# Fixed PSUM and weight-split tiles in place of rotating pool slots, one rescale per pair across both PSUM banks, and a longer lag before the third product

A Trainium2 kernel in Tile, reviewed for correctness before it was run.

## The reference

~~~python
import numpy as np
import jax
import jax.numpy as jnp
def _softmax(x, axis=-1):
    return jax.nn.softmax(x, axis=axis)
def _gelu(x):
    return jax.nn.gelu(x, approximate=True)
def _silu(x):
    return jax.nn.silu(x)
def _sigmoid(x):
    return jax.nn.sigmoid(x)
def _layernorm(x, axis=-1, eps=1e-5):
    m = jnp.mean(x, axis=axis, keepdims=True)
    v = jnp.var(x, axis=axis, keepdims=True)
    return (x - m) / jnp.sqrt(v + eps)
def _scatter_add(tgt, idx, src, axis=0):
    return tgt.at[idx].add(src)
def _segment_sum(src, seg, n):
    return jax.ops.segment_sum(src, seg, n)
kernel_name = 'mk_rec_standalone_d1_rec_d1349f'
def setup_inputs(seed: int = 0):
    np.random.seed(seed)
    _w = jnp.asarray
    def _rec_inputs():
        import jax
        import jax.numpy as jnp
        _rk = jax.random.key(seed)
        r_inputs = 7.22013e-05 + 1.00017 * jax.random.normal(jax.random.fold_in(_rk, 1), (1024, 32, 128), jnp.float32)
        return r_inputs
    r_inputs = _rec_inputs()
    def _L0_rec_setup():
        import jax, jax.numpy as jnp
        import numpy as np
        import itertools
        FIELD_SIZE = 32
        EMBED_SIZE = 128
        _pairs = np.array(list(itertools.combinations(range(FIELD_SIZE), 2)), dtype=np.int32)
        I_IDX = jnp.asarray(_pairs[:, 0])
        J_IDX = jnp.asarray(_pairs[:, 1])
        key = jax.random.key(seed)
        k1, k2 = jax.random.split(key)
        B = 2048
        P = FIELD_SIZE * (FIELD_SIZE - 1) // 2
        inputs = jax.random.normal(k1, (B, FIELD_SIZE, EMBED_SIZE), dtype=jnp.float32)
        W = jax.random.normal(k2, (P, EMBED_SIZE, EMBED_SIZE), dtype=jnp.float32) * (1.0 / np.sqrt(EMBED_SIZE))
        return {'inputs': inputs, 'W': W}
    _L0_rec_all = _L0_rec_setup()
    _L0_rec_in = {k: v for k, v in _L0_rec_all.items() if k in ('W', )}
    del _L0_rec_all
    return {
        "r_inputs": r_inputs,
        "L0_rec_W": _L0_rec_in["W"],
    }
def reference(r_inputs, L0_rec_W):
    import jax
    import jax.numpy as jnp
    def _L0_rec_ref(inputs, W):
        import jax, jax.numpy as jnp
        import numpy as np
        import itertools
        FIELD_SIZE = 32
        EMBED_SIZE = 128
        _pairs = np.array(list(itertools.combinations(range(FIELD_SIZE), 2)), dtype=np.int32)
        I_IDX = jnp.asarray(_pairs[:, 0])
        J_IDX = jnp.asarray(_pairs[:, 1])
        v_i = inputs[:, I_IDX, :]
        v_j = inputs[:, J_IDX, :]
        transformed = jnp.einsum('bpd,ped->bpe', v_i, W)
        return transformed * v_j
    y = _L0_rec_ref(r_inputs, L0_rec_W)
    return y
~~~

## The kernel before

This version passed the check below.

~~~python
from contextlib import ExitStack
import concourse.bass as bass
import concourse.tile as tile
from concourse import mybir
from concourse._compat import with_exitstack
F32 = mybir.dt.float32
F32R = mybir.dt.float32r
ALU = mybir.AluOpType
P = 128
NF = 32
NQ = NF * (NF - 1) // 2
BT = 1024
HB = 512
WC = 2
WL = 8
OG = 4
EPS = 2.0**-12
NATIVE = 5
SHARED = 26
XDLAG = 10
LAG = 3
SPREAD = 18
PB = 4
WB = 3
WLEAD = 12
XAFTER = 54
WRING = 12
XLEAD = 5
XG = 4
NE = 14
ROWS = 8 * NE
WAPART = tuple(range(12, 62, 2))
BACK = 3
XAT = (313, 219, 141, 52)
OWAIT = 20
XSTEP = 6
SLAG = 2
HALF = range(72, 81)
PB = 4
def _pairs():
    return [(i, j) for i in range(NF - 2, -1, -1) for j in range(i + 1, NF)]
@with_exitstack
def kernel_body(
    ctx: ExitStack,
    tc: tile.TileContext,
    xt: bass.AP,
    wt: bass.AP,
    out: bass.AP,
):
    nc = tc.nc
    pairs = _pairs()
    nchunk = NQ // WC
    xpool = ctx.enter_context(tc.tile_pool(name="x", bufs=1))
    spool = ctx.enter_context(tc.tile_pool(name="xs", bufs=2))
    rpool = ctx.enter_context(tc.tile_pool(name="wr", bufs=WB))
    wpool = ctx.enter_context(tc.tile_pool(name="ws", bufs=4))
    opool = ctx.enter_context(tc.tile_pool(name="o", bufs=1))
    ppool = ctx.enter_context(tc.tile_pool(name="ps", bufs=PB, space=bass.MemoryType.PSUM))
    x_sb = {}
    def load_x(f, pieces=1, eng=None):
        if f == 0:
            t = rpool.tile([P, WL, P], F32, tag="w", name="x_0").rearrange("p q e -> p (q e)")
        else:
            t = xpool.tile([P, BT], F32, tag=f"x{f}", name=f"x_{f}")
        s = BT // pieces
        for k in range(pieces):
            (eng or nc.sync).dma_start(out=t[:, k * s : (k + 1) * s], in_=xt[f, :, k * s : (k + 1) * s])
        x_sb[f] = t
    w_raw = {}
    mark = xpool.tile([32, 16], F32, tag="mark", name="mark")
    def move_on(k):
        nc.gpsimd.dma_start(out=mark[: 2 * k], in_=xt[0, : 2 * k, :16].rearrange("(b a) n -> a b n", a=k))
    def load_apart(dst, src):
        nc.gpsimd.dma_start(out=dst[:ROWS], in_=src[:ROWS].rearrange("(b a) m n -> a b m n", a=NE))
        nc.sync.dma_start(out=dst[ROWS:], in_=src[ROWS:])
    group = {}
    def load_group(k, m):
        if m == XG - 1:
            group[k] = xpool.tile([P, XG, BT], F32, tag=f"g{k}", name=f"x_g{k}")
        f = XG * k + 1 + m
        x_sb[f] = group[k][:, m, :]
        nc.sync.dma_start(out=x_sb[f], in_=xt[f])
    def load_w(c, splits=(0, WL), eng=nc.sync):
        w_raw[c] = rpool.tile([P, WL, P], F32, tag="w", name=f"w_{c}")
        if c in WAPART:
            load_apart(w_raw[c], wt[c])
            return
        for a, b in zip(splits, splits[1:]):
            eng.dma_start(out=w_raw[c][:, a:b, :], in_=wt[c, :, a:b, :])
    scaled, taken, halved = {}, {}, {}
    def apart(inst, other, reason="the halves of a pair lie in two banks"):
        if other is not None:
            tc.declare_no_dep(inst.ins, other.ins, reason=reason)
    w_s, spent = {}, []
    def split_w(c, u):
        k = c * WC % WL
        raw = w_raw[c * WC // WL][:, k : k + WC, :].rearrange("p q e -> p (q e)")
        h, l, d = [wpool.tile([P, WC * P], F32R, tag=t, name=f"{t}_{c}") for t in ("wh", "wl", "wd")]
        halved[c] = nc.scalar.mul(h, raw, 1.0 - 2.0**-13)
        apart(halved[c], halved.get(c - 4), "one engine writes both, in order")
        nc.gpsimd.tensor_tensor(l, raw, h.bitcast(F32), ALU.subtract)
        nc.gpsimd.tensor_scalar(d, h.bitcast(F32), EPS, 1.0, ALU.mult, ALU.mult)
        nc.gpsimd.tensor_tensor(d, l.bitcast(F32), d.bitcast(F32), ALU.subtract)
        w_s[c] = (h, l, d)
        if (c + 1) * WC % WL == 0:
            spent.append(c * WC // WL)
    x_s = {}
    later = []
    def split_x(f, a, u):
        if a == 0:
            x_s[f] = [spool.tile([P, BT], F32R, tag=t, name=f"{t}_{f}") for t in ("xh", "xl", "xd")]
        s = slice(a, a + HB)
        h, l, d = [t[:, s] for t in x_s[f]]
        nc.scalar.mul(h, x_sb[f][:, s], 1.0 - 2.0**-13)
        nc.gpsimd.tensor_tensor(l, x_sb[f][:, s], h.bitcast(F32), ALU.subtract)
        nc.gpsimd.tensor_scalar(l, l.bitcast(F32), 1.0 / EPS, 1.0, ALU.mult, ALU.mult)
        if f == 0 and a > 0:
            spent.append("x")
        if f > NF - 2 - NATIVE - SHARED:
            later.append((min(u + XDLAG, 2 * first_q[f] + LAG - 1), d, h.bitcast(F32), l.bitcast(F32)))
        else:
            nc.gpsimd.tensor_tensor(d, h.bitcast(F32), l.bitcast(F32), ALU.subtract)
    nq0 = NATIVE * (NATIVE + 1) // 2
    c0 = nq0 // WC
    first_q = {i: q for q, (i, j) in reversed(list(enumerate(pairs)))}
    todo = []
    for c in range(c0, nchunk):
        todo.append(((c - 3) * WC + 1, max(c * WC, nq0), lambda u, c=c: split_w(c, u)))
    for i in range(NF - 2 - NATIVE, -1, -1):
        for a in range(0, BT, HB):
            at = first_q[i + 1] + 1 if i < NF - 3 - NATIVE else 2
            if 0 < i < SPREAD:
                at += (NF - 2 - i) * (2 + 3 * (a > 0)) // 10
            todo.append((at, first_q[i], lambda u, i=i, a=a: split_x(i, a, u)))
    todo.sort(key=lambda t: t[1])
    load_w(0, (0, 1, WL), nc.sync)
    load_x(NF - 2, pieces=2, eng=nc.scalar)
    load_x(NF - 1, pieces=2, eng=nc.scalar)
    load_x(NF - 3)
    load_x(NF - 4)
    load_w(1, eng=nc.sync)
    for f in range(NF - 5, NF - 4 - XLEAD, -1):
        load_x(f)
    load_w(2, eng=nc.sync)
    w_at = {}
    for c in range(WB, -(-NQ // WL)):
        free = (c - WB + 1) * WL if (c - WB) * WL < nq0 else 0
        if c < WRING:
            w_at[max(c * WL - 3 * WC + 1 - WLEAD, free)] = c
    back = []
    last = NQ // WL
    ring = [*range(WRING - WB, XAFTER + 1), "x", *range(XAFTER + 1, last)]
    ngroup = NF // XG // 2
    group_at = {q + XSTEP * (XG - 1 - m): (k, m) for k, q in enumerate(XAT) for m in range(XG)}
    assert all(q + 5 < first_q[XG * k + m + 2] for q, (k, m) in group_at.items())
    until = {f"g{k}": q - OWAIT for k, q in enumerate(XAT)}
    used = {t: n - 9 for n, t in enumerate(("s0", "s1", "s2", *sorted(until, reverse=True)))}
    kept = {}
    def out_tile(g):
        t = min((t for t in used if (g + 1) * OG <= until.get(t, NQ + OG)), key=used.get)
        used[t] = g
        if t in until:
            return xpool.tile([P, OG, BT], F32, tag=t, name=f"ot_{g}")
        if not HALF[0] < g <= HALF[-1]:
            kept[t] = opool.tile([P, OG, BT], F32, tag=t, name=f"ot_{g}")
        return kept[t]
    ctx.enter_context(tc.manual_schedule())
    po, ots, stores = {}, {}, []
    def first(u):
        q, h = divmod(u, 2)
        i, c = pairs[q][0], q // WC
        r = slice(q % WC * P, (q % WC + 1) * P)
        s = slice(h * HB, (h + 1) * HB)
        if h == 0:
            po[q] = ppool.tile([P, BT], F32, tag="po", name=f"po_{q}")
        if q < nq0:
            nc.tensor.matmul(po[q][:, s], w_raw[q // WL][:, q % WL, :], x_sb[i][:, s], start=True, stop=True)
        else:
            for t in (0, 1):
                m = nc.tensor.matmul(po[q][:, s], w_s[c][t][:, r], x_s[i][t][:, s], start=t == 0, stop=t == 1)
                apart(m, scaled.get(u - 1) if h else None)
            scaled[u] = nc.scalar.mul(po[q][:, s], po[q][:, s], 1.0 + EPS)
            apart(scaled[u], taken.get(q - PB), "TensorE's products, which this waits for, have waited for it")
    def second(u):
        q, h = divmod(u, 2)
        i, j = pairs[q]
        r = slice(q % WC * P, (q % WC + 1) * P)
        s = slice(h * HB, (h + 1) * HB)
        if q >= nq0:
            m = nc.tensor.matmul(
                po[q][:, s], w_s[q // WC][2][:, r], x_s[i][2][:, s], start=False, stop=True, skip_group_check=True
            )
            apart(m, scaled[u ^ 1])
        g, k = divmod(q, OG)
        if k == 0 and h == 0:
            ots[g] = out_tile(g)
        if q >= NQ - 2:
            nc.vector.tensor_tensor(ots[g][:, k, s], po[q][:, s], x_sb[j][:, s], ALU.mult)
        elif h == 1:
            taken[q] = nc.vector.tensor_tensor(ots[g][:, k, :], po.pop(q), x_sb[j], ALU.mult)
            if HALF[0] < g <= HALF[-1]:
                apart(taken[q], taken.get(q - 3 * OG), "one engine writes both, in order")
        if q >= NQ - 2:
            stores.append((u + SLAG, out[g, :, k, s], ots[g][:, k, s]))
        elif g == 0 or q >= NQ - OG:
            if h == 1:
                stores.append((u + SLAG, out[g, :, k], ots[g][:, k]))
        elif g in HALF:
            if k % 2 == 1 and h == 1:
                stores.append((u + SLAG, out[g, :, k - 1 : k + 1], ots[g][:, k - 1 : k + 1]))
        elif k == OG - 1 and h == 1:
            stores.append((u + SLAG, out[g], ots[g]))
    for u in range(2 * NQ + LAG + SLAG):
        q = u // 2
        if u < 2 * NQ:
            i, j = pairs[q]
            if u % 2 == 0 and j == i + 1 and XG * ngroup < i - 2 - XLEAD:
                load_x(i - 2 - XLEAD)
            first(u)
            if u == 2 * nq0:
                move_on(5)
            if u % 2 == 0 and q in group_at:
                load_group(*group_at[q])
            if u % 2 == 1 and q in w_at:
                load_w(w_at[q])
            if u % 2 == 0 and q in back:
                move_on(16 - NE if max(w_raw) < WAPART[-1] else 13)
        if LAG <= u < 2 * NQ + LAG:
            second(u - LAG)
        while stores and stores[0][0] <= u - LAG:
            nc.scalar.dma_start(*stores.pop(0)[1:])
        if u % 2 == 1:
            ready = [t for t in todo if t[0] <= q]
            if ready:
                ready[0][2](u)
                todo.remove(ready[0])
        if ring[WB:] and ring[0] in spent:
            ring.pop(0)
            c = ring[WB - 1]
            if c == "x":
                load_x(0)
            else:
                load_w(c)
            if c in WAPART:
                back.append(q + BACK)
        while later and later[0][0] <= u:
            nc.vector.tensor_tensor(*later.pop(0)[1:], ALU.subtract)
    assert not todo and not later and not stores
def kernel(**inputs):
    import numpy as _np
    import concourse.bacc as _bacc
    from concourse.bass_utils import run_bass_kernel_spmd as _run
    perm = _np.array([i * (2 * NF - 1 - i) // 2 + j - i - 1 for i, j in _pairs()])
    x = _np.asarray(inputs["r_inputs"])
    w = _np.asarray(inputs["L0_rec_W"])
    xt = _np.ascontiguousarray(x.transpose(1, 2, 0))
    wt = _np.ascontiguousarray(w[perm].reshape(NQ // WL, WL, P, P).transpose(0, 3, 1, 2))
    for c in WAPART:
        wt[c, :ROWS] = wt[c, :ROWS].reshape(NE, 8, WL, P).transpose(1, 0, 2, 3).reshape(ROWS, WL, P).copy()
    nc = _bacc.Bacc("TRN2", target_bir_lowering=False, num_devices=1, dynamic_dma_scratch_size=2048)
    arrays, args = {}, []
    for name, a in (("xt", xt), ("wt", wt)):
        arrays[f"in_{name}_dram"] = a
        args.append(nc.dram_tensor(f"in_{name}_dram", a.shape, mybir.dt.from_np(a.dtype), kind="ExternalInput").ap())
    args.append(nc.dram_tensor("out_0_dram", (-(-NQ // OG), P, OG, BT), F32, kind="ExternalOutput").ap())
    with tile.TileContext(nc) as tc:
        kernel_body(tc, *args)
    r = _run(nc, [arrays], core_ids=[0])
    got = r.results[0]["out_0_dram"]
    y = _np.empty((BT, NQ, P), _np.float32)
    y[:, perm, :] = got.transpose(3, 0, 2, 1).reshape(BT, -1, P)[:, :NQ]
    return y
~~~

## The change

From pair 15 on, the kernel forms each pair's product from split operands: two matmuls, a rescale by 1 + EPS in PSUM on ScalarE, a correcting third matmul, then a multiply by `x_sb[j]` on VectorE. This version allocates the four PSUM tiles and four sets of weight-split tiles once and reuses them by index, so ordering comes from the accesses to each tile rather than from slot releases. The two half-width rescales become one instruction over the whole pair. `LAG` grows from 3 to 4 to leave time for the rescale, and the direct VectorE-on-ScalarE wait is dropped because the third product already carries that order.

~~~diff
--- before.py
+++ after.py
@@ -17,9 +17,9 @@
 EPS = 2.0**-12
 NATIVE = 5
 SHARED = 26
 XDLAG = 10
-LAG = 3
+LAG = 4
 SPREAD = 18
 PB = 4
 WB = 3
 WLEAD = 12
@@ -52,11 +52,11 @@
     nchunk = NQ // WC
     xpool = ctx.enter_context(tc.tile_pool(name="x", bufs=1))
     spool = ctx.enter_context(tc.tile_pool(name="xs", bufs=2))
     rpool = ctx.enter_context(tc.tile_pool(name="wr", bufs=WB))
-    wpool = ctx.enter_context(tc.tile_pool(name="ws", bufs=4))
+    wpool = ctx.enter_context(tc.tile_pool(name="ws", bufs=1))
     opool = ctx.enter_context(tc.tile_pool(name="o", bufs=1))
-    ppool = ctx.enter_context(tc.tile_pool(name="ps", bufs=PB, space=bass.MemoryType.PSUM))
+    ppool = ctx.enter_context(tc.tile_pool(name="ps", bufs=1, space=bass.MemoryType.PSUM))
     x_sb = {}
     def load_x(f, pieces=1, eng=None):
         if f == 0:
             t = rpool.tile([P, WL, P], F32, tag="w", name="x_0").rearrange("p q e -> p (q e)")
@@ -87,16 +87,17 @@
             return
         for a, b in zip(splits, splits[1:]):
             eng.dma_start(out=w_raw[c][:, a:b, :], in_=wt[c, :, a:b, :])
     scaled, taken, halved = {}, {}, {}
-    def apart(inst, other, reason="the halves of a pair lie in two banks"):
+    def apart(inst, other, reason):
         if other is not None:
             tc.declare_no_dep(inst.ins, other.ins, reason=reason)
     w_s, spent = {}, []
+    w_t = [[wpool.tile([P, WC * P], F32R, tag=f"{t}{k}", name=f"{t}_{k}") for t in ("wh", "wl", "wd")] for k in range(4)]
     def split_w(c, u):
         k = c * WC % WL
         raw = w_raw[c * WC // WL][:, k : k + WC, :].rearrange("p q e -> p (q e)")
-        h, l, d = [wpool.tile([P, WC * P], F32R, tag=t, name=f"{t}_{c}") for t in ("wh", "wl", "wd")]
+        h, l, d = w_t[c % 4]
         halved[c] = nc.scalar.mul(h, raw, 1.0 - 2.0**-13)
         apart(halved[c], halved.get(c - 4), "one engine writes both, in order")
         nc.gpsimd.tensor_tensor(l, raw, h.bitcast(F32), ALU.subtract)
         nc.gpsimd.tensor_scalar(d, h.bitcast(F32), EPS, 1.0, ALU.mult, ALU.mult)
@@ -165,40 +166,41 @@
             kept[t] = opool.tile([P, OG, BT], F32, tag=t, name=f"ot_{g}")
         return kept[t]
     ctx.enter_context(tc.manual_schedule())
     po, ots, stores = {}, {}, []
+    po_t = [ppool.tile([P, BT], F32, tag=f"po{k}", name=f"po_{k}") for k in range(PB)]
     def first(u):
         q, h = divmod(u, 2)
         i, c = pairs[q][0], q // WC
         r = slice(q % WC * P, (q % WC + 1) * P)
         s = slice(h * HB, (h + 1) * HB)
         if h == 0:
-            po[q] = ppool.tile([P, BT], F32, tag="po", name=f"po_{q}")
+            po[q] = po_t[q % PB]
         if q < nq0:
             nc.tensor.matmul(po[q][:, s], w_raw[q // WL][:, q % WL, :], x_sb[i][:, s], start=True, stop=True)
         else:
             for t in (0, 1):
-                m = nc.tensor.matmul(po[q][:, s], w_s[c][t][:, r], x_s[i][t][:, s], start=t == 0, stop=t == 1)
-                apart(m, scaled.get(u - 1) if h else None)
-            scaled[u] = nc.scalar.mul(po[q][:, s], po[q][:, s], 1.0 + EPS)
-            apart(scaled[u], taken.get(q - PB), "TensorE's products, which this waits for, have waited for it")
+                nc.tensor.matmul(po[q][:, s], w_s[c][t][:, r], x_s[i][t][:, s], start=t == 0, stop=t == 1)
+            if h == 1:
+                scaled[q] = nc.scalar.mul(po[q], po[q], 1.0 + EPS)
+                apart(scaled[q], taken.get(q - PB), "TensorE's products, which this waits for, have waited for it")
     def second(u):
         q, h = divmod(u, 2)
         i, j = pairs[q]
         r = slice(q % WC * P, (q % WC + 1) * P)
         s = slice(h * HB, (h + 1) * HB)
         if q >= nq0:
-            m = nc.tensor.matmul(
+            nc.tensor.matmul(
                 po[q][:, s], w_s[q // WC][2][:, r], x_s[i][2][:, s], start=False, stop=True, skip_group_check=True
             )
-            apart(m, scaled[u ^ 1])
         g, k = divmod(q, OG)
         if k == 0 and h == 0:
             ots[g] = out_tile(g)
         if q >= NQ - 2:
             nc.vector.tensor_tensor(ots[g][:, k, s], po[q][:, s], x_sb[j][:, s], ALU.mult)
         elif h == 1:
             taken[q] = nc.vector.tensor_tensor(ots[g][:, k, :], po.pop(q), x_sb[j], ALU.mult)
+            apart(taken[q], scaled.get(q), "TensorE's product, which this waits for, has waited for it")
             if HALF[0] < g <= HALF[-1]:
                 apart(taken[q], taken.get(q - 3 * OG), "one engine writes both, in order")
         if q >= NQ - 2:
             stores.append((u + SLAG, out[g, :, k, s], ots[g][:, k, s]))
~~~

## The check

The check is the build for the chip, then a run in the instruction-level simulator with its race detector on. The run must end, and the outputs must be finite and agree with the reference within bounds. The ways it can end:

A. it passes
B. a data race: two accesses to the same memory (SBUF, PSUM or DRAM) that nothing orders, a PSUM bank conflict among them
C. a semaphore race: a wait that different increments can meet, or an increment or clear that is not ordered with a wait and can change what the wait sees
D. deadlock or hang: instructions wait on each other for ever, whether the build finds the cycle, the simulator stops, or the run times out
E. NaN or inf turns up in an output or on the way
F. wrong values: finite, but they differ from the reference by more than the check allows
G. a read of memory that was never written or still holds another tile's data, or an access out of bounds
H. the build refuses the kernel: no space, an operand or instruction that the hardware rules do not allow, or a check of the builder such as low-precision accumulation
I. the chip stops the program with an error

## The review, before the run

**Weight tiles `w_t[c % 4]` (least trusted).** Nothing now stops a split from being written in code before the last use of the set it overwrites, so the order of the code decides.
- The last reader of set c is the third matmul of pair 2c+1, half 1, which is `second(4c+3)`. With `LAG = 4` it is issued at u = 4c+7.
- `split_w(c+4)` becomes ready at q = (c+1)*2+1 = 2c+3. It runs only on odd u, so u = 4c+7 at the earliest.
- These meet on the same trip. In the loop body `second(u - LAG)` stands before the `ready[0][2](u)` block, so the read precedes the write and the write gets a write-after-read wait on TensorE. A lag of 5 would break this; 4 just fits.
- First reuse: c = 11 over c = 7. Pair 15 half 1 is read at u = 35, and the split comes at u = 35 or later, after it.

**`apart(halved[c], halved.get(c - 4), ...)`** drops only the ScalarE write-after-write edge. The waits on the GpSimd and TensorE readers of `h` remain, and those readers had themselves waited for the old write. Order is therefore kept transitively.

**Split x tiles (`spool`, two slots).** Field i takes the slot of field i+2. Let f = `first_q[i+1]`.
- The last read of field i+2 is `second(2f-1)`, at u = 2f+3.
- `split_x(i)` has `at` = f+1 or more, so u is at least 2f+3, again after `second` in the same trip. The release precedes the new first write, so there is no slot deadlock.
- Fields 25 and 24 may start from q = 2, on empty slots.
- The delayed `d` is written by u = `2 * first_q[f] + LAG - 1` = 2·first_q+3 at the latest. Its first reader comes at 2·first_q+4.

**PSUM tiles `po_t[q % PB]`.** Four tiles of 4 KiB fill the eight banks, the same as before.
- `taken[q]` is issued at u = 2q+5 and the next `start=True` matmul into the tile at u = 2q+8. That matmul waits for the VectorE read.
- `scaled[q]` is issued only at h == 1, after all four products, so both halves are written when it reads them. It waits on TensorE for both.
- Dropping `scaled[q]` against `taken[q-4]` is sound, because `scaled[q]` waits for matmuls that waited for that read.
- Dropping `taken[q]` against `scaled[q]` is sound. Both third matmuls write what ScalarE wrote and so wait for it, and `taken[q]` waits for both.
- Native pairs (q < 15) have no `scaled`, so `scaled.get(q)` is None and `apart` skips.
- The last two pairs are read by halves without any `apart`, so their waits stay complete.

**Bank conflicts.** ScalarE now covers two banks of one tile. TensorE's next products go to other tiles, and the third product of the same tile waits. Removing the old `apart` calls on the halves only adds order.

**Written-bits.** Each half has its own bank. The `start=True` matmul sets the bits, ScalarE leaves them alone, and the `start=False` third product accumulates. The Trainium skill's PSUM page says ScalarE writes neither set nor clear them.

**Space and rules.** `ws` holds 12 tags of 1 KiB, the same 12 KiB as before. A 1024-element fp32 ScalarE operand spans two adjacent banks; the one-bank limit applies to matmul outputs, and VectorE already reads the same span.

**Outputs and stores.** Stores move with `LAG`, and the loop bound `2 * NQ + LAG + SLAG` still drains the last. Output tiles sharing a tag with an x group end 20 pairs before that group's load, so one extra half-step does not matter.

**Python.** Every `apart` call passes a reason now that the default is gone. `scaled` is keyed by q everywhere it is read. Tags and names are distinct.

**Numerics.** The rescale is elementwise with the same factor, so widening it changes no value.

**Deadlock.** All waits point backward in the code order, including the tight reuses above.

Chances: A 89%, B 4%, C 1%, D 2%, E 0.5%, F 1.5%, G 0.5%, H 1%, I 0.5%.
Forecast: A.

## The result

The version passed the check. It also gave the right result on a Trainium2 chip.

## Which parts matter

Each of these was run through the same check:

- the change without its part at lines 56 to 91 (from `wpool = ctx.enter_context(tc.tile_pool(name="ws", bufs=4))`) of the kernel before: was refused by the build ("ValueError: Not enough space for pool "o" with 48 kb per partition, max_allocated=0 in MemoryType.SB. There was 13.78125 kb per partition left /   Pool allocated at kernel.py:57 /   line 269, in kernel: kernel_body(tc, *args)")

## Why

The version holds because every reuse of a fixed tile comes after the last use in code order, and the accesses themselves carry the waits. The race detector was on and reported nothing.

**Space: the point a run decides.** `w_t` has 4 sets of 3 tags, each tile `WC * P` fp32 values, or 1 KiB per partition. With `bufs=1` that is 12 KiB, the same as 3 tags with 4 slots before.

With the part at lines 56 to 91 left out, the 12 tags keep `bufs=4` and take 48 KiB, 36 KiB more. The build then refused pool "o", which needs 48 KiB (three 16 KiB tiles), with 13.78125 KiB left. Give back the 36 KiB and 49.78125 KiB is left, so the real version fits with under 2 KiB to spare. The refusal names SBUF only. Four PSUM tags of 4 KiB with `bufs=4` would ask for 64 KiB of a 16 KiB partition, but that was not run on its own.

**Weight sets: `h, l, d = w_t[c % 4]`.** The last reader of set c is the third matmul of pair 2c+1, half 1, which is `second(4c+3)` on trip u = 4c+7. `split_w(c+4)` may run from q = 2c+3, and only on odd u, so also from u = 4c+7.

In that trip `second(u - LAG)` stands above the `ready` block. The matmul reads the old `d`, and the GpSimd write then waits for it. The first reuse is exactly this tight. Split 11 becomes ready at q = 17, nothing else is waiting then, and it runs at u = 35, the trip of pair 15's last third product.

With `LAG = 5` that product would come at u = 36, after the overwrite, and would use set 11's `d`. The tile handle is the same object, so no slot wait would object. The correction would be wrong at roughly the size of EPS, and whether the check's bounds catch that is not run.

**PSUM: `po[q] = po_t[q % PB]`.** `taken[q]` is issued at u = 2q+5 and the next `start=True` product into the tile at u = 2q+8. The product therefore waits for VectorE's read. In code order, any lag up to 6 keeps this.

**Waits that were dropped.** Each has a substitute on the same bytes.
- `taken[q]` skips `scaled[q]`. Both third products write what the rescale wrote, so they wait for it, and `taken[q]` waits for both.
- `scaled[q]` skips `taken[q-4]`. The first products of pair q have waited for that read, and the rescale waits for those products.
- The old exemption of a third product from the other half's rescale had to go. One rescale now covers both banks, so an exempted third product could have run beside it. The exemption on the first products has nothing left to name, since no rescale is issued between the halves.

**Numbers.** The factor and the three products are unchanged, and each half keeps its own bank. The ScalarE rescale does not touch the written-bits, so `start=False` still accumulates.

**Not settled.** No run separates `LAG = 4` from the other edits, so whether lag 3 would pass here is open. No run removes a single `apart` call, so the need for each exemption is untested.

## On a chip

This version also gave the right result on a Trainium2 chip, so the simulator's pass is borne out there for the input that was run. The Trainium skill's PSUM page says two engines in one bank and quadrant at once raise an error and can return wrong data. That this cannot happen here rests on the chain of waits in the code. The chip result agrees with that chain, and nothing shown says how many times it was run.

## The review in hindsight

The forecast was right. The deciding step was the trip count for the weight sets: "These meet on the same trip. In the loop body `second(u - LAG)` stands before the `ready[0][2](u)` block". It turned a worrying reuse without slot releases into a plain write-after-read, and it tied the new lag to its limit.

The PSUM part was equally sound: each dropped wait was matched to the third products or the start products that carry it. The space line, "12 tags of 1 KiB, the same 12 KiB as before", is what the refused build bears out.

Two places were thinner than they could be. The space line did not set the 12 KiB against the rest of SBUF, where less than 2 KiB is spare after pool "o". The output tile line gave a margin in pairs without working it out. The last store from an output tile that shares a group's tag goes out at least 35 trips ahead of that group's first load, so nothing hung on it.

## What to carry to other kernels

When rotating slots become one tag per tile, multiply tags by `bufs` again: leaving the old count in place here made the build refuse a later pool that had not changed. Then find, for each fixed tile, the trip of its last read and of its next write, and if they are the same trip, look at which block stands first in the loop body. For every declared absence of a dependency between accesses to the same bytes or bank, name the third instruction that waits for the earlier side and is waited for by the later one, and check that neither of those waits is itself declared away.
